# Modulated transformer block: multi-head attention, then top-two mixture of experts

A Trainium2 kernel in raw Bass, and a series of changes to it. Each change is traced through the code, then its result is given.

The kernel runs in three blocks. `prepare` normalises and modulates four batches, projects queries, keys and values, splits queries and keys into three bf16 parts and stores them as term rows in DRAM. `attend` walks 256 steps in which the tensor engine fills three rotating score banks, the scalar engine takes the exponentials into `probs`, and `add_ctx` accumulates the context of eight tiles in `ps_ctx`, while routing work runs beside it. `mix` walks 78 expert tiles: the sync queue loads rows, the vector engine copies one expert's weights into a ring of four `w_tile` buffers, and the GpSimd queue scatters the results to `y_rows`. Within a block, explicit semaphore counts and in-order engine streams order these engines against each other.

## The inputs

The reference program's inputs, by name, type and shape:

~~~text
L0_attn_x: float32 [4, 1024, 128]
L0_attn_Wq: float32 [128, 128]
L0_attn_Wk: float32 [128, 128]
L0_attn_Wv: float32 [128, 128]
L0_attn_Wo: float32 [128, 128]
L0_ffn_rw1: float32 [128, 128]
L0_ffn_rb1: float32 [128]
L0_ffn_rw2: float32 [128, 8]
L0_ffn_rb2: float32 [8]
L0_ffn_we1: float32 [8, 128, 512]
L0_ffn_be1: float32 [8, 512]
L0_ffn_we2: float32 [8, 512, 128]
L0_ffn_be2: float32 [8, 128]
L0_c: float32 [4, 128]
L0_wmod: float32 [128, 768]
~~~

## The kernel

This version passes the check below. Parts that the changes do not touch are left out, as marked.

~~~python
from contextlib import ExitStack
import concourse.bass as bass
import concourse.mybir as mybir
import numpy as np
F32 = mybir.dt.float32
BF16 = mybir.dt.bfloat16
I32 = mybir.dt.int32
ALU = mybir.AluOpType
ACT = mybir.ActivationFunctionType
AX = mybir.AxisListType
P = 128
B, S, D = 4, 1024, 128
HEADS, HD = 16, 8
NE, HID = 8, 512
NT = S // P
GH = 4
GROUPS = HEADS // GH
NG = B * GROUPS
GF = GH * HD
EPS = 1e-5
BANK = 512
TERMS = ((0, 0), (0, 1), (1, 0), (1, 1), (0, 2), (2, 0))
TERM_ROWS = len(TERMS) * HD
SCORE_ROWS = TERM_ROWS + 3
ROW_TILE = P // 2
STEPS = 16
ALL_STEPS = NG * STEPS
LEAD = 16
HALVES = 2 * NG
HT = NT // 2
HALF_UNITS = GH * HT
UNITS = GH * NT
TURN_LEAD = 4
ALL_UNITS = NG * UNITS
CHUNKS = 2 * NG
RING = 3
BANKS_S = 3
SETS = 3
ROUTE_BANKS = 2
HC = HID // P
EARLY = B - 1
ROOM = (EARLY * S // P, S // P)
TILES = (EARLY * 2 * S // P + NE - 1, 2 * S // P + NE - 1)
FIRST_ROOM = (0, NE * ROOM[0] + 1)
SLOT_TILES = FIRST_ROOM[1] + NE * ROOM[1] + 1
ALL_TILES = sum(TILES)
SLOT_W = D + 1
WRING = 4
QRING = 12
NOWHERE = 1 << 24
Y_ROWS = 2 * B * S
YRING = 8
CLEAR = 6
CLEARS = SLOT_TILES // CLEAR
W_UP, W_B1, W_B2, W_END = 0, HID, HID + HC, HID + HC + D
assert CLEARS * CLEAR == SLOT_TILES
PAD = 4
ROUTE = ("ctx0", "ctx1", "proj0", "proj1", "turn0", "turn1", "router0", "router1", "logits0", "logits1", "counts")
# ... lines 59 to 70 left out
def build(nc, t):
    with ExitStack() as ctx:
        def sb(name, shape, dt=F32):
            return ctx.enter_context(nc.sbuf_tensor(name, shape, dt))
        def scratch(name, shape, dt):
            return nc.dram_tensor(name, shape, dt, kind="Internal").ap()
        k = {
# ... lines 78 to 93 left out
            "weights_in": ctx.enter_context(nc.semaphore("weights_in")),
        }
        k["routing"] = routing(nc, ctx, k)
        with ExitStack() as operands:
            for name in ("q_set", "k_set"):
                k[name] = [operands.enter_context(nc.sbuf_tensor(f"{name}{i}", [P, 2, S], BF16)) for i in range(SETS)]
            k["v_grp"] = [operands.enter_context(nc.sbuf_tensor(f"v_grp{i}", [P, NT, GH, 32], F32))
                          for i in range(2)]
            k["set_in"] = [operands.enter_context(nc.semaphore(f"set_in{i}")) for i in range(SETS)]
            k["zero_rows"] = operands.enter_context(nc.sbuf_tensor("zero_rows", [P, CLEAR * SLOT_W], F32))
            k["slots_cleared"] = operands.enter_context(nc.semaphore("slots_cleared"))
            k["parts"] = [operands.enter_context(nc.sbuf_tensor(f"parts{i}", [P, 3, S], BF16)) for i in range(2)]
            for name in ("part_ready", "part_stored"):
                k[name] = [operands.enter_context(nc.semaphore(f"{name}{i}")) for i in range(3)]
# ... lines 108 to 110 left out
LOADS = 4
MINUS_ONES = float(np.array([0xBF80BF80], np.uint32).view(np.float32)[0])
def load_set(sp, k, group):
    i = group % SETS
    for dst, src in ((k["q_set"][i], k["q_terms"]), (k["k_set"][i], k["k_terms"])):
        for r in range(2):
            row = ROW_TILE * r
            sp.dma_start(dst[row:row + TERM_ROWS, :, :],
                         src[:, group, r].rearrange("t f u n -> t f (u n)")).then_inc(k["set_in"][i], 16)
def stored_by(b, part):
    return 16 * 2 * b * sum(term[0] == part for term in TERMS)
def store_parts(sp, k, b):
    for part in range(3):
        for qk, name in enumerate(("q_terms", "k_terms")):
            terms = k[name].rearrange("t (b g) r f u n -> t b (g r f u) n", b=B)
            sp.wait_ge(k["part_ready"][part], 2 * b + qk + 1)
            for n, term in enumerate(TERMS):
                if term[qk] == part:
                    sp.dma_start(terms[n, b], k["parts"][qk][:, part, :]).then_inc(k["part_stored"][part], 16)
def prepare(nc, t, k):
    with ExitStack() as ctx:
        def sb(name, shape, dt=F32):
            return ctx.enter_context(nc.sbuf_tensor(name, shape, dt))
        def sem(name):
            return ctx.enter_context(nc.semaphore(name))
# ... lines 136 to 154 left out
        ps = [ctx.enter_context(nc.psum_tensor(f"prep{i}", [P, 2 * BANK], F32)) for i in range(4)]
        ps_t, ps_q, ps_k, ps_v = ps
        c_in, wmod_in, weights_in, rope_in = sem("c_in"), sem("wmod_in"), sem("qkv_weights_in"), sem("rope_in")
        first_x_in = [sem(f"first_x_in{half}") for half in range(2)]
        x_in = [sem(f"x_in{b}") for b in range(1, B)]
        later_consts_in = sem("later_consts_in")
        ident_zeroed, ident_ready = sem("ident_zeroed"), sem("ident_ready")
        zeros_ready = sem("zeros_ready")
        constants_ready = sem("constants_ready")
        silu_cb_ready = sem("silu_cb_ready")
        mod_ps_ready = sem("mod_ps_ready")
        mod_copied = sem("mod_copied")
        mod_ready = sem("mod_ready")
        dve_done = sem("prep_dve_done")
        var_ready, scale_ready, shift_ready = sem("var_ready"), sem("scale_ready"), sem("shift_ready")
        xn_ready = sem("xn_ready")
        xm_ready = sem("xm_ready")
        h_ready = sem("h_ready")
        h_t_ps_ready, h_t_ready = sem("h_t_ps_ready"), sem("h_t_ready")
        qk_ps_ready, v_ps_ready, v_taken = sem("qk_ps_ready"), sem("v_ps_ready"), sem("v_taken")
        rot_ready, rest_ready = sem("rot_ready"), sem("rest_ready")
        block = ctx.enter_context(nc.Block())
        HALF = [slice(0, NT // 2), slice(NT // 2, NT)]
        x_rows = t["x"].rearrange("b (t p) d -> p b t d", p=P)
        later_loads = [(k["wo"], t["wo_t"]), (k["rw1"], t["rw1"]), (k["rw2"], t["rw2"]), (k["rb1"], t["rb1"]),
                       (k["rb2"], t["rb2"].to_broadcast([P, NE])), (k["before"], t["before"])]
        @block.sync
        def _(sp):
            for n, half in enumerate(HALF):
                sp.dma_start(k["x"][:, 0, half], x_rows[:, 0, half]).then_inc(first_x_in[n], 16)
            for dst, src in ((wq, t["wq_t"]), (wk, t["wk_t"]), (wv, t["wv_t"])):
                sp.dma_start(dst[:], src).then_inc(weights_in, 16)
            sp.dma_start(k["x"][:, 1], x_rows[:, 1]).then_inc(x_in[0], 16)
            sp.dma_start(rope[:], t["rope"]).then_inc(rope_in, 16)
            for b in range(2, B):
                sp.dma_start(k["x"][:, b], x_rows[:, b]).then_inc(x_in[b - 1], 16)
            for dst, src in later_loads:
                sp.dma_start(dst[:], src).then_inc(later_consts_in, 16)
            store_parts(sp, k, 0)
            for part in range(3):
                sp.wait_ge(part_stored[part], stored_by(1, part))
            for g in range(SETS):
                load_set(sp, k, g)
            for b in range(1, B):
                store_parts(sp, k, b)
            sp.wait_ge(later_consts_in, 16 * len(later_loads))
        @block.gpsimd
        def _(pool):
            pool.memset(k["rsqrt_exp"][:], -0.5).then_inc(ident_zeroed, 1)
            pool.memset(k["ident"][:], 0.0).then_inc(ident_zeroed, 1)
            pool.memset(k["ident16"][:], 0.0).then_inc(ident_zeroed, 1)
            pool.wait_ge(ident_zeroed, 3)
            for m in ("ident", "ident16"):
                pool.affine_select(out=k[m][:], in_=k[m][:], compare_op=ALU.not_equal, fill=1.0, base=0,
                                   pattern=[[-1, P]], channel_multiplier=1).then_inc(ident_ready, 1)
            def norm_scale(b):
                pool.wait_ge(var_ready, b + 1)
                pool.tensor_tensor(scale[:, b], var_eps[:, b], k["rsqrt_exp"][:], ALU.pow).then_inc(scale_ready, 1)
            def modulate(b):
                shape = [P, NT // 2, D]
                pool.wait_ge(mod_ready, b + 1)
                for n, half in enumerate(HALF):
                    pool.wait_ge(xn_ready, 2 * b + n + 1)
                    pool.tensor_tensor(xm[:, half], xn[:, half], k["mod"][:, b, 1, :].unsqueeze(1).to_broadcast(shape),
                                       ALU.mult).then_inc(xm_ready, 1)
                    pool.wait_ge(xm_ready, 2 * b + n + 1)
                    if b:
                        pool.wait_ge(h_t_ps_ready, 2 * b - 1 + n)
                    pool.tensor_tensor(h[:, half], xm[:, half], k["mod"][:, b, 0, :].unsqueeze(1).to_broadcast(shape),
                                       ALU.add).then_inc(h_ready, 1)
            pool.memset(k["v_grp"][0][:], 0.0).then_inc(zeros_ready, 1)
            pool.memset(k["v_grp"][1][:], 0.0).then_inc(zeros_ready, 1)
            for b in range(B):
                norm_scale(b)
                modulate(b)
            pool.memset(k["zero_rows"][:], 0.0).then_inc(ident_zeroed, 1)
            pool.wait_ge(ident_zeroed, 4)
            pool.memset(k["zero_rows"][:].rearrange("p (r w) -> p r w", w=SLOT_W).bitcast(I32)[:, :, D:], NOWHERE)
        @block.scalar
        def _(act):
# ... lines 235 to 239 left out
            def copy_mod(b):
                act.wait_ge(mod_ps_ready, b + 1)
                for half in range(2):
                    at = (2 * b + half) * 3 * D
                    act.copy(mod[:, at:at + 3 * D], ps[b][:, half * BANK:half * BANK + 3 * D]).then_inc(mod_copied, 1)
            def norm_rows(b):
                act.wait_ge(shift_ready, b + 1)
                for n in range(2):
                    if b:
                        act.wait_ge(xm_ready, 2 * (b - 1) + n + 1)
                    for i in range(n * NT // 2, (n + 1) * NT // 2):
                        ins = act.activation(xn[:, i, :], k["x"][:, b, i, :], ACT.Identity,
# ... lines 252 to 258 left out
            for b in range(B):
                if b:
                    act.wait_ge(v_ps_ready, b)
                for c in range(2):
                    act.wait_ge(h_t_ps_ready, 2 * b + c + 1)
                    act.copy(h_t[:, c * BANK:(c + 1) * BANK],
                             ps_t[:, c * BANK:(c + 1) * BANK]).then_inc(h_t_ready, 1)
                if b + 1 < B:
                    norm_rows(b + 1)
# ... lines 268 to 276 left out
        def _(dve):
            own = Count()
            def link(ins):
                ins.then_inc(dve_done, 1)
                dve.wait_ge(dve_done, own.more())
            def norm_variance(b):
                for half in range(2):
                    if b == 0:
                        dve.wait_ge(first_x_in[half], 16)
                    elif half == 0:
                        dve.wait_ge(x_in[b - 1], 16)
                    for i in range(half * NT // 2, (half + 1) * NT // 2):
                        dve.bn_stats(stats[:, b, i, :], k["x"][:, b, i, :]).then_inc(dve_done, 1)
                dve.wait_ge(dve_done, own.more(NT))
                for i in range(NT):
                    dve.bn_aggr(mean_var[:, b, i, :], stats[:, b, i, :]).then_inc(dve_done, 1)
                dve.wait_ge(dve_done, own.more(NT))
                dve.tensor_scalar(var_eps[:, b], mean_var[:, b, :, 1], EPS, None, ALU.add).then_inc(var_ready, 1)
            def norm_shift(b):
                dve.wait_ge(scale_ready, b + 1)
                dve.scalar_tensor_tensor(out=shift[:, b], in0=mean_var[:, b, :, 0], scalar=-1.0, in1=scale[:, b],
                                         op0=ALU.mult, op1=ALU.mult).then_inc(shift_ready, 1)
            def minus_ones(i):
                for r in range(2):
# ... lines 301 to 304 left out
            dve.wait_ge(mod_copied, 1)
            dve.tensor_scalar(trio[:, 0, 0, 1, :], trio[:, 0, 0, 1, :], 1.0, None, ALU.add).then_inc(mod_ready, 1)
            norm_shift(0)
            minus_ones(1)
# ... lines 309 to 312 left out
            dve.wait_ge(mod_copied, 2 * B)
            dve.tensor_scalar(trio[:, 1:, 0, 1, :], trio[:, 1:, 0, 1, :], 1.0, None, ALU.add).then_inc(dve_done, 1)
            dve.wait_ge(dve_done, own.more())
            dve.sem_inc(mod_ready, B - 1)
            norm_shift(1)
            minus_ones(2)
            dve.wait_ge(rope_in, 16)
            for b in range(B):
                for qk in range(2):
                    dve.wait_ge(qk_ps_ready, 2 * b + qk + 1)
                    dve.tensor_tensor(rot[qk][:], ps[1 + qk][:], rope[:], ALU.mult).then_inc(rot_ready, 1)
                for qk in range(2):
                    dve.wait_ge(part_ready[0], 2 * b + qk + 1)
                    dve.tensor_tensor(rest[qk][:], rot[qk][:], parts[qk][:, 0, :],
                                      ALU.subtract).then_inc(rest_ready, 1)
                if b + 2 < B:
                    norm_variance(b + 2)
                if b:
                    dve.wait_ge(part_stored[2], stored_by(b, 2))
                for qk in range(2):
                    dve.wait_ge(part_ready[1], 2 * b + qk + 1)
                    dve.tensor_tensor(parts[qk][:, 2, :], rest[qk][:], parts[qk][:, 1, :],
                                      ALU.subtract).then_inc(part_ready[2], 1)
                if b + 2 < B:
                    norm_shift(b + 2)
                if b == 0:
                    gate = k["mod"][:].rearrange("p b (u s) d -> p (b u) s d", u=2)[:, :, 2, :]
                    one_c = trio[:, :, 1, 1, :]
                    dve.tensor_scalar(one_c, one_c, 1.0, None, ALU.add)
                    link(dve.tensor_scalar(g_sign[:], gate, 0.0, 2.0, ALU.is_ge, ALU.mult))
                    link(dve.scalar_tensor_tensor(out=g_size[:], in0=gate, scalar=-1.0, in1=gate, op0=ALU.mult,
                                                  op1=ALU.max))
                    link(dve.tensor_scalar(g_size[:], g_size[:], 0.25, None, ALU.max))
                    dve.scalar_tensor_tensor(out=gate, in0=g_sign[:], scalar=-1.0, in1=g_size[:], op0=ALU.add,
                                             op1=ALU.mult)
        @block.tensor
        def _(pe):
            pe.wait_ge(silu_cb_ready, 1)
            pe.wait_ge(wmod_in, 16)
            for b in range(B):
                for half in range(2):
                    ins = pe.matmul(ps[b][:, half * BANK:half * BANK + 3 * D], silu_cb[:, b, :],
                                    wmod[:, half * 3 * D:(half + 1) * 3 * D], start=True, stop=True)
                ins.then_inc(mod_ps_ready, 1)
            pe.wait_ge(ident_ready, 2)
            pe.wait_ge(weights_in, 16 * 3)
            for b in range(B):
                for n in range(2):
                    pe.wait_ge(h_ready, 2 * b + n + 1)
                    if b:
                        pe.wait_ge(h_t_ready, 2 * (b - 1) + n + 1)
                    else:
                        pe.wait_ge(mod_copied, 2)
                    for i in range(n * NT // 2, (n + 1) * NT // 2):
                        ins = pe.transpose(ps_t[:, i * P:(i + 1) * P], h[:, i, :], k["ident"][:])
                    ins.then_inc(h_t_ps_ready, 1)
                for qk, w in enumerate((wq, wk)):
                    if b:
                        pe.wait_ge(rot_ready, 2 * (b - 1) + qk + 1)
                    else:
                        pe.wait_ge(mod_copied, 2 * (qk + 2))
                    for c in range(2):
                        pe.wait_ge(h_t_ready, 2 * b + c + 1)
                        ins = pe.matmul(ps[1 + qk][:, c * BANK:(c + 1) * BANK], w[:], h_t[:, c * BANK:(c + 1) * BANK],
                                        start=True, stop=True)
                    ins.then_inc(qk_ps_ready, 1)
                if b:
                    pe.wait_ge(v_taken, b)
                else:
                    pe.wait_ge(mod_copied, 2 * B)
                for i in range(NT):
                    ins = pe.matmul(ps_v[:, i * P:(i + 1) * P], h_t[:, i * P:(i + 1) * P], wv[:],
                                    start=True, stop=True)
                ins.then_inc(v_ps_ready, 1)
# ... lines 387 to 391 left out
ROUTE_AT = dict(zip(ROUTE, (0, 2, 5, 8, 24, 26, 29, 31, 34, 36, 45)))
# ... lines 393 to 415 left out
SLOT = score_slots()
# ... lines 417 to 422 left out
def attend(nc, t, k):
    with ExitStack() as ctx:
        def sb(name, shape, dt=F32):
            return ctx.enter_context(nc.sbuf_tensor(name, shape, dt))
        def psum(name, shape, dt=F32):
            return ctx.enter_context(nc.psum_tensor(name, shape, dt))
        def sem(name):
            return ctx.enter_context(nc.semaphore(name))
# ... lines 431 to 461 left out
        def _(sp):
            def negated_rows(h):
                g, c = h // 2, h % 2
                sp.wait_ge(slot_taken, SLOT["negated", h] + 1)
                for head in range(GH):
                    row = ROW_TILE * (head % 2) + TERM_ROWS
                    sp.dma_start(q_set[g % SETS][row:row + 3, head // 2, c * BANK:(c + 1) * BANK],
                                 max_rows[h % 2][head * 3 * HT:(head + 1) * 3 * HT, :]
                                 ).then_inc(rows_in[g % SETS], 16)
            clear = k["slots"].rearrange("(n p r) w -> n p (r w)", p=P, r=CLEAR)
            def clear_slots(first, n):
                for i in range(first, min(first + n, CLEARS)):
                    sp.dma_start(clear[i], k["zero_rows"][:]).then_inc(k["slots_cleared"], 16)
            def load_weights():
                w_all, w_down = k["w_all"], k["w_down"]
                sp.dma_start(w_all[:, :, W_UP:W_B1], t["we1"].rearrange("e d h -> d e h")).then_inc(k["weights_in"], 16)
                sp.dma_start(w_all[:, :, W_B1:W_B2], t["be1"]).then_inc(k["weights_in"], 16)
                for e in range(NE):
                    sp.dma_start(w_all[:, e, W_B2:W_END],
                                 t["be2"][e:e + 1, :].to_broadcast([P, D])).then_inc(k["weights_in"], 16)
                    sp.dma_start(w_down[:, e],
                                 t["we2"][e].rearrange("(c p) d -> p c d", p=P)).then_inc(k["weights_in"], 16)
            negated_rows(0)
            for part in range(3):
                sp.wait_ge(k["part_stored"][part], stored_by(B, part))
            per_group = 9
            negated_rows(1)
            for g in range(1, NG):
                clear_slots((g - 1) * per_group, per_group)
                if g == 8:
                    load_weights()
                for c in range(2):
                    negated_rows(2 * g + c)
                    if c or g + SETS - 1 >= NG:
                        continue
                    sp.wait_ge(set_used, g)
                    load_set(sp, k, g + SETS - 1)
        @block.gpsimd
        def _(pool):
            def fill(g):
                if g >= 2:
                    pool.wait_ge(v_used, g - 1)
                pool.tensor_copy(v_grp[g % 2][:, :, :, 0:HD].rearrange("p t h f -> p (t h) f"),
                                 k["v"][:, g].rearrange("p t (h f) -> p (t h) f", h=GH)).then_inc(v_ready, 1)
            def norm_ctx(chunk):
                b, g, c = chunk // 2 // GROUPS, chunk // 2 % GROUPS, chunk % 2
# ... lines 508 to 510 left out
                pool.tensor_tensor(out, view[:, :, :, 0:HD],
                                   inv_sum[chunk % 2][:].rearrange("p (t h) -> p t h", h=GH).unsqueeze(3)
                                   .to_broadcast([P, 4, GH, HD]), ALU.mult).then_inc(r.ctx_ready, 1)
            def split_max(h):
                top, out = row_max, max_parts[h % 2]
# ... lines 516 to 524 left out
            def step(s):
# ... lines 526 to 533 left out
                if 0 <= b < EARLY:
                    if n == 10:
                        pool.wait_ge(slot_taken, SLOT["proj1", b] + 1)
                        rows.gate(b)
                        rows.residual(b)
# ... lines 539 to 547 left out
                    for half in range(2):
                        if n == ROUTE_AT[f"router{half}"] + 1:
                            pool.wait_ge(slot_taken, SLOT[f"router{half}", b] + 1)
                            route.silu(half)
                    if n == 46:
                        pool.wait_ge(slot_taken, SLOT["counts", b] + 1)
                        places.slots(b, 0)
                    if n == 47:
# ... lines 556 to 575 left out
        def _(pe):
            def max_scores(n):
                g, u, tile, c = n // UNITS, n // 2 % 2, n % UNITS // 4, n % 2
                if n % UNITS == 0:
                    pe.wait_ge(set_in[g % SETS], 16 * LOADS * (g // SETS + 1))
                if n >= 2:
                    pe.wait_ge(max_taken, n - 1)
# ... lines 583 to 589 left out
            def bank_of(what):
                n = SLOT[what]
                if n >= BANKS_S:
                    pe.wait_ge(slot_taken, n - BANKS_S + 1)
                return ps_scores[n % BANKS_S]
            def scores(s, place):
                head, g, c, tile = place, s // STEPS, s // NT % 2, s % NT
                if s % NT == 0 and place == 0:
                    pe.wait_ge(rows_in[g % SETS], 16 * GH * (2 * (g // SETS) + c + 1))
                bank = bank_of((s, place))
                r, u = head % 2, head // 2
                operand = slice(ROW_TILE * r, ROW_TILE * r + SCORE_ROWS)
                pe.matmul(bank[:], k_set[g % SETS][operand, u, tile * P:(tile + 1) * P],
                          q_set[g % SETS][operand, u, c * BANK:(c + 1) * BANK],
                          start=True, stop=True).then_inc(slot_ready, 1)
            def add_ctx(s):
                g, tile = s // STEPS, s % NT
                pe.wait_ge(slot_taken, SLOT[s, GH - 1] + 1)
                if s % STEPS == 0:
                    pe.wait_ge(v_ready, g + 1)
                if tile == 0 and s:
                    pe.wait_ge(ctx_t_ready, s // NT)
                for head in range(GH):
                    ins = pe.matmul(ps_ctx[32 * head:32 * head + 32, :], v_grp[g % 2][:, tile, head, :],
                                    probs[:, s % RING, head, :], start=tile == 0, stop=tile == NT - 1)
                    if head == 0 and s % STEPS == STEPS - 1:
                        ins.then_inc(set_used, 1)
                    if head == 0 and s % STEPS == 0 and s:
                        ins.then_inc(v_used, 1)
                ins.then_inc(ctx_added, 1)
            def turn_negated(h):
                bank = bank_of(("negated", h))
                pe.wait_ge(max_parts_ready, h + 1)
                pe.transpose(bank[:].bitcast(BF16)[0:GH * 3 * HT, 0:P],
                             max_parts[h % 2][:].rearrange("p h c t -> p (h c t)"),
                             k["ident16"][:]).then_inc(slot_ready, 1)
            def turn_ctx(chunk):
                bank = bank_of(("turned", chunk))
                pe.wait_ge(ctx_t_ready, chunk + 1)
                for i in range(4):
                    ins = pe.transpose(bank[:, i * P:(i + 1) * P], ctx_t[chunk % 2][:, i * P:(i + 1) * P],
                                       k["ident"][:])
                ins.then_inc(slot_ready, 1)
            def step(s):
                first, second = units(s)
                if s + 1 < ALL_STEPS:
                    scores(s + 1, 1)
                    scores(s + 1, 2)
                add_ctx(s)
                if s + 1 < ALL_STEPS:
                    scores(s + 1, 3)
                if s + 2 < ALL_STEPS:
                    scores(s + 2, 0)
                if first is not None:
                    max_scores(first)
                    max_scores(second)
                for what, n in beside(s):
                    if what == "negated":
                        turn_negated(n)
                    elif what == "turned":
                        turn_ctx(n)
                    else:
                        route_slot(what, n)
            route = route_on_pe(pe, k, r)
            def route_slot(what, b):
                if what == "ctx0":
                    pe.wait_ge(r.ctx_ready, CHUNKS // B * (b + 1))
                if what in ("turn0", "turn1"):
                    pe.wait_ge(r.h_ready, b + 1)
                if what == "counts":
                    pe.wait_ge(r.both_ready, b + 1)
                if what in ("logits0", "logits1"):
                    pe.wait_ge(r.act_ready, 4 * b + 2 * (int(what[-1]) + 1))
                if (source := route.source(what)) is not None:
                    pe.wait_ge(slot_taken, SLOT[source, b] + 1)
                route.run(what, b, bank_of((what, b))).then_inc(slot_ready, 1)
            for n in range(HALF_UNITS + TURN_LEAD):
# ... lines 667 to 677 left out
        def _(act):
            def exp(s, place):
                n = SLOT[s, place]
                act.wait_ge(slot_ready, n + 1)
                if s >= RING and place == 0:
                    act.wait_ge(ctx_added, s - RING + 1)
                act.activation(probs[:, s % RING, place, :], ps_scores[n % BANKS_S][:], ACT.Exp,
                               scale=float(HD) ** -0.5).then_inc(slot_taken, 1)
            def copy_ctx(chunk):
                act.wait_ge(ctx_added, NT * (chunk + 1))
                act.copy(ctx_t[chunk % 2][:], ps_ctx[:]).then_inc(ctx_t_ready, 1)
            def copy_turned(chunk):
                n = SLOT["turned", chunk]
                act.wait_ge(slot_ready, n + 1)
                if chunk >= 2:
                    act.wait_ge(r.ctx_ready, chunk - 1)
                act.copy(turned[chunk % 2][:], ps_scores[n % BANKS_S][:]).then_inc(slot_taken, 1)
            def copy_negated(h):
                n = SLOT["negated", h]
                act.wait_ge(slot_ready, n + 1)
                if h >= 2:
                    act.wait_ge(rows_in[(h - 2) // 2 % SETS], 16 * GH * (2 * ((h - 2) // 2 // SETS) + h % 2 + 1))
                act.copy(max_rows[h % 2][:],
                         ps_scores[n % BANKS_S][:].bitcast(BF16)[0:GH * 3 * HT, 0:P]).then_inc(slot_taken, 1)
            def step(s):
                if s + 1 < ALL_STEPS:
# ... lines 704 to 722 left out
            def route_slot(what, b):
# ... lines 724 to 729 left out
                if what == "counts" and b:
                    act.wait_ge(r.slot_ready, b)
                route.take(what, ps_scores[n % BANKS_S]).then_inc(slot_taken, 1)
            copy_negated(0)
            for place in range(GH):
# ... lines 735 to 740 left out
        def _(dve):
# ... lines 742 to 746 left out
            def join_halves(h):
# ... lines 748 to 750 left out
                dve.tensor_tensor(row_max[:], half_max[h % 2][:, 0], half_max[h % 2][:, 1],
                                  ALU.max).then_inc(row_max_ready, 1)
            def invert_sums(chunk):
                dve.wait_ge(slot_taken, SLOT["turned", chunk] + 1)
                view = turned[chunk % 2][:].rearrange("p (t c) -> p t c", c=32)
                dve.reciprocal(inv_sum[chunk % 2][:], view[:, :, HD]).then_inc(sums_inverted, 1)
# ... lines 757 to 765 left out
            def route_piece(s, place):
# ... lines 767 to 774 left out
                if 75 <= at < 81:
                    if at == 75:
                        dve.wait_ge(slot_taken, SLOT["logits1", b] + 1)
                        if b:
                            dve.wait_ge(r.slot_ready, b)
# ... lines 780 to 798 left out
def routing(nc, ctx, k):
    def sb(name, shape, dt=F32):
        return ctx.enter_context(nc.sbuf_tensor(name, shape, dt))
    def sem(name):
        return ctx.enter_context(nc.semaphore(name))
# ... lines 804 to 868 left out
def route_rows(eng, k, r, step, steps, parts):
    def mod(b, i, at):
        return k["mod"][:, b, i, :].unsqueeze(1).to_broadcast([P, at.stop - at.start, D])
    def by_parts(op):
        n = NT // parts
        for i in range(parts):
            op(slice(n * i, n * (i + 1))).then_inc(step, 1)
        eng.wait_ge(step, steps.more(parts))
    def gate(b):
        by_parts(lambda at: eng.tensor_tensor(r.gated[:, at], r.attn[:, at], mod(b, 2, at), ALU.mult))
    def residual(b):
        by_parts(lambda at: eng.tensor_tensor(k["x"][:, b, at], k["x"][:, b, at], r.gated[:, at], ALU.add))
        eng.sem_inc(r.x1_ready, 1)
    def norm(b, half):
        if half == 0:
            eng.wait_ge(r.scale_ready, b + 1)
        for i in range(half * NT // 2, (half + 1) * NT // 2):
            eng.tensor_scalar(r.xn[:, i, :], k["x"][:, b, i, :], r.mean_var[:, i, 0:1], r.scale[:, i:i + 1],
                              ALU.subtract, ALU.mult).then_inc(step, 1)
        eng.wait_ge(step, steps.more(NT // 2))
    def modulate(b):
# ... lines 890 to 989 left out
    def link(ins):
        ins.then_inc(step, 1)
        eng.wait_ge(step, steps.more())
# ... lines 993 to 1020 left out
def route_on_dve(dve, k, r):
    step, steps = r.dve_step, r.dve_steps
    def link(ins):
        ins.then_inc(step, 1)
        dve.wait_ge(step, steps.more())
# ... lines 1026 to 1039 left out
    def add_bias():
        link(dve.tensor_tensor(r.logit[:], r.logit_in[:], r.rb2[:].unsqueeze(1).to_broadcast(wide), ALU.add))
# ... lines 1042 to 1068 left out
    def tiles(stage):
# ... lines 1070 to 1079 left out
        dve.tensor_tensor(r.end[:], r.start[:], r.tiles_f[:], ALU.add).then_inc(step, 1)
        dve.tensor_scalar(r.skip[:], r.tiles_f[:], -1.0, float(ROOM[stage]), ALU.mult, ALU.add).then_inc(step, 1)
        dve.wait_ge(step, steps.more(2))
        link(dve.tensor_tensor(r.ended[:, 0:n], r.end[:].unsqueeze(1).to_broadcast(wide), number, ALU.is_le))
        dve.tensor_reduce(r.expert_f[:, 0:n], r.ended[:, 0:n], axis=AX.X, op=ALU.add).then_inc(step, 1)
        dve.tensor_tensor(r.skipped[:, 0:n], r.ended[:, 0:n], r.skip[:].unsqueeze(1).to_broadcast(wide),
                          ALU.mult).then_inc(step, 1)
        dve.wait_ge(step, steps.more(2))
        link(dve.tensor_reduce(r.tile_f[:, 0:n], r.skipped[:, 0:n], axis=AX.X, op=ALU.add))
# ... lines 1089 to 1100 left out
def route_on_pe(pe, k, r):
    SOURCES = {"proj0": "ctx0", "proj1": "ctx1", "router0": "turn0", "router1": "turn1", "logits0": "router0",
# ... lines 1103 to 1137 left out
def mix(nc, t, k):
    with ExitStack() as ctx:
        def sb(name, shape, dt=F32):
            return ctx.enter_context(nc.sbuf_tensor(name, shape, dt))
        def psum(name, shape, dt=F32):
            return ctx.enter_context(nc.psum_tensor(name, shape, dt))
        def sem(name):
            return ctx.enter_context(nc.semaphore(name))
# ... lines 1146 to 1174 left out
        LATE = B - 1
        gated_weight = rows[1]
        COMBINE_AT = (TILES[0] + 7, TILES[0] + 12)
        GATED_AT = TILES[0] + 18
        block = ctx.enter_context(nc.Block())
        def y_sent(tile):
            return [(i, 16 * len(range(i, tile, YRING))) for i in range(YRING)]
        @block.sync
        def _(sp):
            tiles = k["slots"].rearrange("(n p) w -> n p w", p=P)
            y_rows = k["y_rows"].rearrange("(n b t p) d -> n b p t d", n=2, b=B, p=P)
            out = t["out"].rearrange("b (t p) d -> b p t d", p=P)
            def load(n):
                if n >= QRING:
                    sp.wait_ge(y_out[(n - QRING) % YRING], 16 * ((n - QRING) // YRING + 1))
                at = sp.value_load(r.tile_at[0:1, n:n + 1], min_val=0, max_val=SLOT_TILES - 1)
                sp.dma_start(slots_in[n % QRING][:], tiles[at]).then_inc(slots_loaded[n % QRING], 16)
            def load_rows(b):
                for half in range(2):
                    part = slice(half * NT // 2, (half + 1) * NT // 2)
                    for n in range(2):
                        sp.dma_start(rows[b % EARLY][n][:, part], y_rows[n, b, :, part]).then_inc(rows_in[b % EARLY][half], 16)
            def store_out(b):
                for half in range(2):
                    part = slice(half * NT // 2, (half + 1) * NT // 2)
                    sp.wait_ge(out_ready, 2 * b + half + 1)
                    sp.dma_start(out[b, :, part], k["x"][:, b, part]).then_inc(out_stored, 16)
            sp.wait_ge(r.tiles_ready, 2)
            sp.wait_ge(r.scattered, scattered_by(EARLY - 1, 1))
            for n in range(ALL_TILES):
                if n == TILES[0]:
                    sp.wait_ge(r.tiles_ready, 4)
                    sp.wait_ge(r.scattered, scattered_by(LATE, 1))
                load(n)
                if n == TILES[0] + 12:
                    for i, sent in y_sent(TILES[0]):
                        sp.wait_ge(y_out[i], sent)
                    for b in range(EARLY):
                        load_rows(b)
            store_out(0)
            store_out(1)
            for i, sent in y_sent(ALL_TILES):
                sp.wait_ge(y_out[i], sent)
            load_rows(LATE)
            store_out(2)
            store_out(LATE)
            sp.wait_ge(out_stored, 16 * 2 * B)
        @block.gpsimd
        def _(pool):
            route = route_on_pool(pool, k, r)
            def send(n):
                pool.wait_ge(slots_loaded[n % QRING], 16 * (n // QRING + 1))
                pool.wait_ge(y_ready, n + 1)
                to = slots_in[n % QRING][:].bitcast(I32)[:, D:]
                pool.indirect_dma_start(k["y_rows"], bass.IndirectOffsetOnAxis(to, axis=0),
                                        y[n % YRING][:], None, bounds_check=Y_ROWS - 1,
                                        oob_is_err=False).then_inc(y_out[n % YRING], 16)
            for n in range(ALL_TILES):
                send(n)
                if n == 6:
                    route.scale(LATE)
                for choice, at in enumerate((24, 30)):
                    if n == at:
                        route.destinations(LATE, choice)
                    if at <= n < at + NT // 2:
                        route.scatter(LATE, choice, (2 * (n - at), 2 * (n - at) + 1))
            for half in range(2):
                part = slice(half * NT // 2, (half + 1) * NT // 2)
                pool.wait_ge(rows_in[LATE % EARLY][half], 16 * 2 * (LATE // EARLY + 1))
                if half == 0:
                    pool.wait_ge(gated_ready, 2)
                second = rows[LATE % EARLY][1][:, part]
                pool.tensor_tensor(second, second, gated_weight[1][:, part], ALU.mult).then_inc(second_ready, 1)
        @block.scalar
        def _(act):
            route = route_on_act(act, k, r, own_silu=True)
            def turned_rows(n):
                act.wait_ge(slots_turned, n + 1)
                act.copy(slots_t[n % 2][:], ps_t[n % 2][:, 0:P]).then_inc(slots_t_ready, 1)
            def hidden(n):
                act.wait_ge(up_ready, n + 1)
                for c in range(HC):
                    ins = act.activation(hid[n % 2][:, c, :], ps_up[n % 2][:, c * P:(c + 1) * P], ACT.Silu,
                                         bias=w_tile[n % WRING][:, W_B1 + c:W_B1 + c + 1])
                ins.then_inc(hid_ready, 1)
            turned_rows(0)
            turned_rows(1)
            hidden(0)
            for n in range(ALL_TILES):
                if n + 2 < ALL_TILES:
                    turned_rows(n + 2)
                if n + 1 < ALL_TILES:
                    hidden(n + 1)
                for what in route_in_mix(n):
                    act.wait_ge(route_ready, ROUTE.index(what) + 1)
                    route.take(what, ps_r[ROUTE.index(what) % ROUTE_BANKS]).then_inc(route_taken, 1)
                    if what == "counts":
                        route.tanh(LATE)
        @block.vector
        def _(dve):
            route = route_on_dve(dve, k, r)
            late = route_rows(dve, k, r, r.dve_step, r.dve_steps, 1)
            places = route_places(dve, k, r, r.dve_step, r.dve_steps)
            def expert(n):
                return dve.value_load(r.expert[0:1, n:n + 1], min_val=0, max_val=NE - 1)
            def copy_w(n, e):
                if n >= WRING:
                    dve.wait_ge(y_ready, n - WRING + 1)
                dve.tensor_copy(w_tile[n % WRING][:], w_all[:, e, :]).then_inc(w_ready, 1)
            def add_bias(n):
                dve.wait_ge(down_ready, n + 1)
                if n >= YRING:
                    dve.wait_ge(y_out[n % YRING], 16 * (n // YRING))
                dve.tensor_tensor(y[n % YRING][:], ps_down[n % 2][:, 0:D], w_tile[n % WRING][:, W_B2:W_END],
                                  ALU.add).then_inc(y_ready, 1)
            def link(ins):
                ins.then_inc(combine_step, 1)
                dve.wait_ge(combine_step, combine_steps.more())
# ... lines 1293 to 1311 left out
            def gate_weight(n):
                if n == 0:
                    dve.wait_ge(out_ready, 2 * 2)
                dve.tensor_tensor(gated_weight[n][:], k["mod"][:, LATE, 5, :].unsqueeze(1).to_broadcast([P, NT, D]),
                                  r.weight[:, LATE, n].unsqueeze(2).to_broadcast([P, NT, D]),
                                  ALU.mult).then_inc(gated_ready, 1)
            def add_late(half):
                part = slice(half * NT // 2, (half + 1) * NT // 2)
                first, second = (rows[LATE % EARLY][n][:, part] for n in range(2))
                x = k["x"][:, LATE, part]
                dve.wait_ge(rows_in[LATE % EARLY][half], 16 * 2 * (LATE // EARLY + 1))
                if half == 0:
                    dve.wait_ge(gated_ready, 2)
                    dve.wait_ge(r.x2_ready, LATE + 1)
                link(dve.tensor_tensor(first, first, gated_weight[0][:, part], ALU.mult))
                link(dve.tensor_tensor(x, x, first, ALU.add))
                dve.wait_ge(second_ready, half + 1)
                dve.tensor_tensor(x, x, second, ALU.add).then_inc(out_ready, 1)
            dve.wait_ge(k["weights_in"], 16 * (2 + 2 * NE))
            whole = slice(0, NT)
            for n in range(WRING - 1):
                copy_w(n, expert(n))
            e = expert(WRING - 1)
            for n in range(ALL_TILES):
                later = n + WRING - 1
                add_bias(n)
                if later < ALL_TILES:
                    copy_w(later, e)
                if later + 1 < ALL_TILES:
                    e = expert(later + 1)
                if n == 3:
                    dve.wait_ge(route_taken, ROUTE.index("proj1") + 1)
                    late.gate(LATE)
                if n == 4:
                    late.residual(LATE)
                if n == 5:
                    for tile in range(NT):
                        route.stats(LATE, tile)
                if n == 6:
                    route.variance(LATE)
                if n in (8, 9):
                    late.norm(LATE, n - 8)
                if n == 10:
                    late.modulate(LATE)
                if n == 11:
# ... lines 1357 to 1396 left out
        def _(pe):
# ... lines 1398 to 1417 left out
            def route_bank(what):
# ... lines 1419 to 1421 left out
                if what in ("turn0", "turn1"):
                    pe.wait_ge(r.h_ready, LATE + 1)
                if what == "counts":
                    pe.wait_ge(r.both_ready, LATE + 1)
# ... lines 1426 to 1458 left out
def kernel(**inputs):
# ... lines 1460 to 1473 left out
    t = {name: nc.dram_tensor(f"in_{name}", a.shape, F32, kind="ExternalInput").ap() for name, a in arrays.items()}
    t["out"] = nc.dram_tensor("out", (B, S, D), F32, kind="ExternalOutput").ap()
# ... lines 1476 to 1478 left out
~~~

## The check

Each version is built for the chip and then run in the instruction-level simulator with its race detector on. The run must end, and the outputs must be finite and agree with the reference within bounds. A version can fail by a data race (a PSUM bank conflict among them), a semaphore race, a deadlock, NaN or inf, wrong values, a read of memory that it has not written, or a refusal by the build. The simulator fills memory that was never written with NaN and refuses most reads of bytes that still belong to an earlier tile.

## Change 1, to the kernel above

This one passes the check and is taken as given; a later change starts from it.

~~~diff
--- before.py
+++ after.py
@@ -602,21 +602,25 @@
                 pe.matmul(bank[:], k_set[g % SETS][operand, u, tile * P:(tile + 1) * P],
                           q_set[g % SETS][operand, u, c * BANK:(c + 1) * BANK],
                           start=True, stop=True).then_inc(slot_ready, 1)
-            def add_ctx(s):
+            def add_ctx(s, half):
                 g, tile = s // STEPS, s % NT
-                pe.wait_ge(slot_taken, SLOT[s, GH - 1] + 1)
-                if s % STEPS == 0:
-                    pe.wait_ge(v_ready, g + 1)
-                if tile == 0 and s:
-                    pe.wait_ge(ctx_t_ready, s // NT)
+                columns = slice(half * BANK // 2, (half + 1) * BANK // 2)
+                if half == 0:
+                    pe.wait_ge(slot_taken, SLOT[s, GH - 1] + 1)
+                    if s % STEPS == 0:
+                        pe.wait_ge(v_ready, g + 1)
+                    if tile == 0 and s:
+                        pe.wait_ge(ctx_t_ready, s // NT)
                 for head in range(GH):
-                    ins = pe.matmul(ps_ctx[32 * head:32 * head + 32, :], v_grp[g % 2][:, tile, head, :],
-                                    probs[:, s % RING, head, :], start=tile == 0, stop=tile == NT - 1)
-                    if head == 0 and s % STEPS == STEPS - 1:
+                    ins = pe.matmul(ps_ctx[32 * head:32 * head + 32, columns], v_grp[g % 2][:, tile, head, :],
+                                    probs[:, s % RING, head, columns],
+                                    start=tile == 0 and half == 0, stop=tile == NT - 1 and half == 1)
+                    if half == 0 and head == 0 and s % STEPS == STEPS - 1:
                         ins.then_inc(set_used, 1)
-                    if head == 0 and s % STEPS == 0 and s:
+                    if half == 0 and head == 0 and s % STEPS == 0 and s:
                         ins.then_inc(v_used, 1)
-                ins.then_inc(ctx_added, 1)
+                if half == 1:
+                    ins.then_inc(ctx_added, 1)
             def turn_negated(h):
                 bank = bank_of(("negated", h))
                 pe.wait_ge(max_parts_ready, h + 1)
@@ -635,9 +639,10 @@
                 if s + 1 < ALL_STEPS:
                     scores(s + 1, 1)
                     scores(s + 1, 2)
-                add_ctx(s)
+                add_ctx(s, 0)
                 if s + 1 < ALL_STEPS:
                     scores(s + 1, 3)
+                add_ctx(s, 1)
                 if s + 2 < ALL_STEPS:
                     scores(s + 2, 0)
                 if first is not None:
@@ -1331,14 +1336,13 @@
             whole = slice(0, NT)
             for n in range(WRING - 1):
                 copy_w(n, expert(n))
-            e = expert(WRING - 1)
             for n in range(ALL_TILES):
                 later = n + WRING - 1
+                if later < ALL_TILES:
+                    e = expert(later)
                 add_bias(n)
                 if later < ALL_TILES:
                     copy_w(later, e)
-                if later + 1 < ALL_TILES:
-                    e = expert(later + 1)
                 if n == 3:
                     dve.wait_ge(route_taken, ROUTE.index("proj1") + 1)
                     late.gate(LATE)
~~~

## Change 2, to the kernel above

~~~diff
--- before.py
+++ after.py
@@ -175,6 +175,8 @@
         rot_ready, rest_ready = sem("rot_ready"), sem("rest_ready")
         block = ctx.enter_context(nc.Block())
         HALF = [slice(0, NT // 2), slice(NT // 2, NT)]
+        def by_pool(b, n):
+            return 2 * b + n if b else 1
         x_rows = t["x"].rearrange("b (t p) d -> p b t d", p=P)
         later_loads = [(k["wo"], t["wo_t"]), (k["rw1"], t["rw1"]), (k["rw2"], t["rw2"]), (k["rb1"], t["rb1"]),
                        (k["rb2"], t["rb2"].to_broadcast([P, NE])), (k["before"], t["before"])]
@@ -182,12 +184,12 @@
         def _(sp):
             for n, half in enumerate(HALF):
                 sp.dma_start(k["x"][:, 0, half], x_rows[:, 0, half]).then_inc(first_x_in[n], 16)
+            sp.dma_start(k["x"][:, 1], x_rows[:, 1]).then_inc(x_in[0], 16)
             for dst, src in ((wq, t["wq_t"]), (wk, t["wk_t"]), (wv, t["wv_t"])):
                 sp.dma_start(dst[:], src).then_inc(weights_in, 16)
-            sp.dma_start(k["x"][:, 1], x_rows[:, 1]).then_inc(x_in[0], 16)
+            sp.dma_start(k["x"][:, 2], x_rows[:, 2]).then_inc(x_in[1], 16)
             sp.dma_start(rope[:], t["rope"]).then_inc(rope_in, 16)
-            for b in range(2, B):
-                sp.dma_start(k["x"][:, b], x_rows[:, b]).then_inc(x_in[b - 1], 16)
+            sp.dma_start(k["x"][:, 3], x_rows[:, 3]).then_inc(x_in[2], 16)
             for dst, src in later_loads:
                 sp.dma_start(dst[:], src).then_inc(later_consts_in, 16)
             store_parts(sp, k, 0)
~~~

The change reorders the sync queue's loads in `prepare`, issuing batch 1 of `x` before the weights and batch 2 before `rope`, and adds a helper `by_pool` that nothing calls. Two things are to be checked: whether each `x_in[b - 1]` is still raised by the load of batch `b` alone, and whether every reader of `wq`, `wk`, `wv` and `rope` waits for the full count of `weights_in` or `rope_in`.

`x_in` holds three semaphores. The new lines pair `x_rows[:, 1]` with `x_in[0]`, `x_rows[:, 2]` with `x_in[1]` and `x_rows[:, 3]` with `x_in[2]`, one load of 16 each. From batch 1 on, `norm_variance(b)` waits for `x_in[b - 1]` to reach 16. `norm_rows(b)` reads the same rows behind `shift_ready`, which follows `scale_ready` and `var_ready` of that batch. No two batches share a semaphore, so issue order cannot satisfy a wait with another batch's data.

The three weight loads add 48 to `weights_in`, and `pe.wait_ge(weights_in, 16 * 3)` stands ahead of the batch loop that uses `wq`, `wk` and `wv`. The Trainium skill's page "DMA: Bandwidth & Descriptors" says that transfers on one semaphore can fill each other's counts; 48 is the sum of all three, reached only when each has landed. `rope_in` gets 16 from one load, awaited before the `rot` products. The reordered loads fill separate destinations with no wait between them, so none can hold up the queue.

Verdict: it passes the check.

Result: the version passed the check.

## Change 3, to the kernel above

~~~diff
--- before.py
+++ after.py
@@ -1331,14 +1331,13 @@
             whole = slice(0, NT)
             for n in range(WRING - 1):
                 copy_w(n, expert(n))
-            e = expert(WRING - 1)
             for n in range(ALL_TILES):
                 later = n + WRING - 1
+                if later < ALL_TILES:
+                    e = expert(later)
                 add_bias(n)
                 if later < ALL_TILES:
                     copy_w(later, e)
-                if later + 1 < ALL_TILES:
-                    e = expert(later + 1)
                 if n == 3:
                     dve.wait_ge(route_taken, ROUTE.index("proj1") + 1)
                     late.gate(LATE)
~~~

The change drops the load of `e` ahead of the `ALL_TILES` loop and the load after `copy_w`, and instead loads `expert(later)` at the top of each iteration. Two things are to be checked: whether `e` names the expert of tile `later` at every `copy_w(later, e)`, and whether the `r.expert` entry, including those of the late stage, is completely written before its `value_load`.

`WRING` is 4, so `later` is `n + 3`. Both `e = expert(later)` and `copy_w(later, e)` stand under `later < ALL_TILES`, which is true for n from 0 to 74, and `add_bias(n)` between them does not bind `e`. Entries 3 to 77 are each loaded and used inside one iteration, and the loop ahead copies entries 0 to 2. All 78 tiles get their own index.

The kernel loads entry m behind `copy_w` in iteration m - 4, before that iteration's routing stages; entry 3 is loaded just ahead of the loop. The new load of entry m opens iteration m - 3 on the same vector stream. Every write and every `wait_ge` that stood before the old load still stands before the new one.

The late entries begin at `TILES[0]`, 55. The kernel reads entry 55 ahead of iteration 51's stages, so entry 55 is written in iteration 50 or earlier, and each later entry likewise before its own old read. The new read comes at the top of iteration 52, on a finished entry.

Verdict: it passes the check.

Result: the version passed the check.

## Change 4, on top of change 1

~~~diff
--- before.py
+++ after.py
@@ -1336,10 +1336,9 @@
             whole = slice(0, NT)
             for n in range(WRING - 1):
                 copy_w(n, expert(n))
+            e = expert(WRING - 1)
             for n in range(ALL_TILES):
                 later = n + WRING - 1
-                if later < ALL_TILES:
-                    e = expert(later)
                 add_bias(n)
                 if later < ALL_TILES:
                     copy_w(later, e)
~~~

The change loads `e` with `expert(WRING - 1)` once ahead of the `ALL_TILES` loop and removes the `expert(later)` load from inside it. Two things are to be checked: whether `e` names the expert of tile `later` at every `copy_w(later, e)`, and whether each `w_tile[n % WRING]` holds the weights belonging to the rows in `slots_in[n % QRING]`.

`e = expert(WRING - 1)` binds `e` to entry 3 of `r.expert`, and no line inside the loop binds it again. Iterations 0 to 74 run `copy_w(later, e)` for tiles 3 to 77, so 75 copies take `w_all[:, e, :]` of one and the same expert. Of these tiles, only those routed to that expert receive the right block.

The rows are chosen separately: `load(n)` reads entry n of `r.tile_at` and fetches that tile into `slots_in[n % QRING]`. The early stage places 3 * 1024 * 2 = 6144 rows, while `ROOM[0]` gives one expert 24 tiles, or 3072 rows. At least 3072 rows therefore belong to an expert other than tile 3's.

Tiles 0 to 2 hold at most 384 of them; for the rest `w_tile` carries a foreign up-projection, and foreign first and second biases, which `hidden` and `add_bias` apply. `send` scatters the results to `y_rows`, `load_rows` brings them back, and they enter `out`. The counts of `w_ready`, `y_ready` and `y_out` are unchanged, so the loop ends normally with wrong finite sums.

Verdict: it gives wrong values.

Result: the version gave wrong values.

~~~text
output 0 (4, 1024, 128): relative error 1.640e-01 (under 2e-2 is asked for); farthest at (1, 206, 43): -9.959977149963379 for -5.439800262451172
~~~

## Change 5, on top of change 2

~~~diff
--- before.py
+++ after.py
@@ -175,8 +175,6 @@
         rot_ready, rest_ready = sem("rot_ready"), sem("rest_ready")
         block = ctx.enter_context(nc.Block())
         HALF = [slice(0, NT // 2), slice(NT // 2, NT)]
-        def by_pool(b, n):
-            return 2 * b + n if b else 1
         x_rows = t["x"].rearrange("b (t p) d -> p b t d", p=P)
         later_loads = [(k["wo"], t["wo_t"]), (k["rw1"], t["rw1"]), (k["rw2"], t["rw2"]), (k["rb1"], t["rb1"]),
                        (k["rb2"], t["rb2"].to_broadcast([P, NE])), (k["before"], t["before"])]
@@ -195,10 +193,11 @@
             store_parts(sp, k, 0)
             for part in range(3):
                 sp.wait_ge(part_stored[part], stored_by(1, part))
-            for g in range(SETS):
-                load_set(sp, k, g)
-            for b in range(1, B):
-                store_parts(sp, k, b)
+            load_set(sp, k, 0)
+            store_parts(sp, k, 1)
+            store_parts(sp, k, 2)
+            load_set(sp, k, 1)
+            store_parts(sp, k, 3)
             sp.wait_ge(later_consts_in, 16 * len(later_loads))
         @block.gpsimd
         def _(pool):
~~~

The change removes the unused `by_pool` and replaces the two loops over `load_set` and `store_parts` in `prepare` with an explicit, interleaved sequence of calls. Two things are to be checked: whether every group's set is loaded, so that each `set_in[g % SETS]` reaches the count `max_scores` awaits, and whether `load_set` reads only `q_terms` and `k_terms` rows whose stores `part_stored` has confirmed.

`load_set` issues four transfers, 64 counts, on `set_in[group % SETS]`. The new sequence calls it for groups 0 and 1 only, so `set_in[2]` stays at 0. In `max_scores`, unit 64 opens group 2 and waits for `set_in[2]` to reach 16 * 4 * (0 + 1) = 64. The tensor engine stops there, and the vector engine waits for the scores of the 65th unit.

The next load that would raise `set_in[2]` is group 5, which `attend` issues at g = 3. Before it, at g = 2, the sync queue must pass `negated_rows(4)`, which waits for slot `("negated", 4)`. That slot holds the maxima of half 4, which begins with unit 64: its `turn_negated(4)` waits for `max_parts_ready` of 5. So the tensor engine waits for the sync queue, and the sync queue for the tensor engine.

The reads of the terms are in order. Groups 0 and 1 belong to batch 0, and both loads follow the waits for `stored_by(1, part)`, 96, 64 and 32.

Verdict: it deadlocks.

Result: the version deadlocked.

~~~text
DeadlockException: Deadlock detected!
simulate(): machine quiescent with 33 timeline(s) still parked — deadlock:
  core 0 I-10068: parked on SemWait { wait: SyncWait { sync_type: semaphore, id: 166, ant_name: Some("max_scores_ready"), wait_mode: sem_ge_imm, wait_value: Some(65), wait_reg: None }, receive_overhead_ns: 7 }
  core 0 I-10070: parked on DeviceAcquire { device: Engine { engine: DVE, component: WAIT_STAGE }, role: OTHER, parts: DeviceParts { mask: 65535, mode: 0 } }
  core 0 I-10072: parked on DeviceAcquire { device: Engine { engine: DVE, component: WAIT_STAGE }, role: OTHER, parts: DeviceParts { mask: 65535, mode: 0 } }
  core 0 I-10074: parked on DeviceAcquire { device: Engine { engine: DVE, component: WAIT_STAGE }, role: OTHER, parts: DeviceParts { mask: 65535, mode: 0 } }
[cut]
~~~
